# Input projection in four-step groups with seven block products instead of eight, and the convolution summed in PSUM

A Trainium2 kernel in raw Bass, reviewed for correctness before it was run.

## The reference

~~~python
import numpy as np
import jax
import jax.numpy as jnp
def _softmax(x, axis=-1):
    return jax.nn.softmax(x, axis=axis)
def _gelu(x):
    return jax.nn.gelu(x, approximate=True)
def _silu(x):
    return jax.nn.silu(x)
def _sigmoid(x):
    return jax.nn.sigmoid(x)
def _layernorm(x, axis=-1, eps=1e-05):
    m = jnp.mean(x, axis=axis, keepdims=True)
    v = jnp.var(x, axis=axis, keepdims=True)
    return (x - m) / jnp.sqrt(v + eps)
def _scatter_add(tgt, idx, src, axis=0):
    return tgt.at[idx].add(src)
def _segment_sum(src, seg, n):
    return jax.ops.segment_sum(src, seg, n)
kernel_name = 'mk_cond_resid_d2_seqx_r4_ea204d'
def setup_inputs(seed: int=0):
    np.random.seed(seed)
    _w = jnp.asarray
    def _rec_inputs():
        import jax
        import jax.numpy as jnp
        _rk = jax.random.key(seed)
        x = -0.000125 + 0.9999 * jax.random.normal(jax.random.fold_in(_rk, 1), (16, 256, 512), jnp.float32)
        _lenS = 256 - jax.random.randint(jax.random.fold_in(_rk, 7), (16,), 0, max(1, 256 // 4) + 1, jnp.int32)
        _lenS2 = 256 - jax.random.randint(jax.random.fold_in(_rk, 8), (16,), 0, max(1, 256 // 4) + 1, jnp.int32)
        cond_2048 = 0.000782532 + 0.100527 * jax.random.normal(jax.random.fold_in(_rk, 11), (16, 512), jnp.float32)
        return (x, cond_2048)
    x, cond_2048 = _rec_inputs()
    def _L0_cond_setup():
        import jax, jax.numpy as jnp
        import numpy as np
        key = jax.random.key(seed)
        k1, k2 = jax.random.split(key)
        B, T, C, K = (4, 1024, 512, 4)
        x = jax.random.normal(k1, (B, T, C), dtype=jnp.float32)
        w = jax.random.normal(k2, (K, 1, C), dtype=jnp.float32) * 0.1
        return {'x': x, 'w': w}
    _L0_cond_all = _L0_cond_setup()
    _L0_cond_in = {k: v for k, v in _L0_cond_all.items() if k in ()}
    del _L0_cond_all
    def _L1_cond_setup():
        import jax, jax.numpy as jnp
        import numpy as np
        B, T, D = (16, 128, 512)
        key = jax.random.key(seed)
        k0, k1, k2, k3 = jax.random.split(key, 4)
        scale = 1.0 / np.sqrt(D)
        return {'initial_state': jax.random.normal(k0, (B, D), jnp.float32), 'inputs': jax.random.normal(k1, (B, T, D), jnp.float32), 'W_ih': jax.random.normal(k2, (D, 3 * D), jnp.float32) * scale, 'W_hh': jax.random.normal(k3, (D, 3 * D), jnp.float32) * scale, 'b_ih': jnp.zeros((3 * D,), jnp.float32), 'b_hh': jnp.zeros((3 * D,), jnp.float32)}
    _L1_cond_all = _L1_cond_setup()
    _L1_cond_in = {k: v for k, v in _L1_cond_all.items() if k in ('W_ih', 'W_hh', 'b_ih', 'b_hh')}
    del _L1_cond_all
    return {'x': x, 'cond_2048': cond_2048, 'L1_cond_W_ih': _L1_cond_in['W_ih'], 'L1_cond_W_hh': _L1_cond_in['W_hh'], 'L1_cond_b_ih': _L1_cond_in['b_ih'], 'L1_cond_b_hh': _L1_cond_in['b_hh']}
def reference(x, cond_2048, L1_cond_W_ih, L1_cond_W_hh, L1_cond_b_ih, L1_cond_b_hh):
    import jax
    import jax.numpy as jnp
    def _L0_cond_ref(x, w):
        import jax, jax.numpy as jnp
        import numpy as np
        K = w.shape[0]
        C = x.shape[-1]
        y = jax.lax.conv_general_dilated(x, w, window_strides=(1,), padding=[(K - 1, 0)], dimension_numbers=('NHC', 'HIO', 'NHC'), feature_group_count=C)
        return y
    def _L1_cond_ref(initial_state, inputs, W_ih, W_hh, b_ih, b_hh):
        import jax, jax.numpy as jnp
        import numpy as np
        B, T, D = (16, 128, 512)
        def cell(h, x):
            gi = x @ W_ih + b_ih
            gh = h @ W_hh + b_hh
            i_r, i_z, i_n = jnp.split(gi, 3, axis=-1)
            h_r, h_z, h_n = jnp.split(gh, 3, axis=-1)
            r = jax.nn.sigmoid(i_r + h_r)
            z = jax.nn.sigmoid(i_z + h_z)
            n = jnp.tanh(i_n + r * h_n)
            h_new = (1.0 - z) * n + z * h
            return (h_new, h_new)
        xs = jnp.swapaxes(inputs, 0, 1)
        _, hs = jax.lax.scan(cell, initial_state, xs)
        return jnp.swapaxes(hs, 0, 1)
    x = x + _L0_cond_ref(x, cond_2048[:, None, :])
    x = x + _L1_cond_ref(cond_2048, x, L1_cond_W_ih, L1_cond_W_hh, L1_cond_b_ih, L1_cond_b_hh)
    return x
_drawn_inputs = setup_inputs
def setup_inputs(seed=0):
    import zlib
    import numpy as np
    out = dict(_drawn_inputs(seed))
    spreads = {'L1_cond_b_ih': (0.0, 0.1), 'L1_cond_b_hh': (0.0, 0.1)}
    factors = {}
    for name, (base, spread) in spreads.items():
        noise = np.random.default_rng([zlib.crc32(name.encode()), seed]).standard_normal(out[name].shape)
        drawn = base * np.exp(spread * noise) if base else spread * noise
        out[name] = jnp.asarray(drawn.astype(out[name].dtype))
    for name, factor in factors.items():
        out[name] = (out[name] * factor).astype(out[name].dtype)
    return out
~~~

## The kernel before

This version passed the check below.

~~~python
import concourse.bass as bass
from concourse import mybir
from contextlib import ExitStack
F32 = mybir.dt.float32
BF16 = mybir.dt.bfloat16
ALU = mybir.AluOpType
ACT = mybir.ActivationFunctionType
P = 128
J, C, D = 4, 4, 32
B, T, F = 16, 256, 512
K = 16
CB = C * B
H = 2
CH = C // H
HB = CH * B
G = 2 * CH
TB = 16
NB = T // TB
BANDED = range(1, C)
NQ = P // G
W2 = 2 * TB
LONG = [(a, min(a + W2, T)) for a in range(W2 + TB, T, W2)]
KEEP = 144
LAP = K - 1 + W2
QT = 4
NT = TB // QT
TAPS = 3 * K
FEW = 4
WARM = 6
LATE = 22
IDLE = {0: 5, 1: 3}
M2 = T // 2
RZ, IN, END = CH * D, 3 * CH * D, 4 * CH * D
Q = 3
THIN = 245
STORES = [(n * TB, (n + 1) * TB) for n in range(NB - 1)] + [(T - 16, T - 8), (T - 8, T - 2), (T - 2, T - 1)]
def build(nc, x, cond, w_ih, w_hh, b_ih, b_hh, out):
    assert J * D == P
    ctx = ExitStack()
    with ctx:
        def sb(name, shape, dt=F32):
            return ctx.enter_context(nc.sbuf_tensor(name, shape, dt))
        def pb(name, n=512):
            return ctx.enter_context(nc.psum_tensor(name, [P, n], F32))
        def sem(name):
            return ctx.enter_context(nc.semaphore(name))
        def halves(name):
            return [sem(f"{name}{f}") for f in range(H)]
        x1 = sb("x1", [P, C, KEEP * B])
        xs = sb("xs", [P, C, TB * B])
        xw = {c: sb(f"xw{c}", [P, NQ, 2, B]) for c in BANDED}
        tz = {c: sb(f"tz{c}", [P, NQ, G * K]) for c in BANDED}
        xb = [sb(f"xb{k}", [P, C, LAP * B]) for k in range(2)]
        cpad = sb("cpad", [P, C, TAPS])
        eye = sb("eye", [P, P])
        wih = sb("wih", [P, C, 3 * C, P])
        whh = sb("whh", [P, C, 4 * F])
        cnd = sb("cnd", [P, C, B])
        bih = sb("bih", [P, 3 * C])
        bhh = sb("bhh", [P, 3 * C])
        bcol = sb("bcol", [P, H, 4, CH])
        bc = sb("bc", [P, H, END])
        pre = sb("pre", [P, B])
        zeros = sb("zeros", [P, 512], BF16)
        gt = sb("gt", [P, H, G, D])
        gn = sb("gn", [P, 2, 2, H, CH, B, 2])
        rz = sb("rz", [P, H, 2, HB, 2])
        an = sb("an", [P, H, HB, 2])
        zcp = sb("zcp", [P, H, 2 * CH, B, 2])
        nzh = sb("nzh", [P, H, 2 * CH, B, 2])
        hp = sb("hp", [P, 2, 2 * C + 1, B, 2])
        pg = [[pb(f"pg{q}{f}") for f in range(H)] for q in range(Q)]
        pcv = [pb(f"pcv{q}") for q in range(2)]
        scratch = nc.dram_tensor("taps", (P, C, TAPS), F32)
        s_cnd = sem("s_cnd")
        s_small = sem("s_small")
        s_xs = sem("s_xs")
        s_wih = [sem(f"s_wih{c}") for c in range(C)]
        s_whh = [sem(f"s_whh{c}") for c in range(C)]
        s_whn = sem("s_whn")
        s_xw = {c: sem(f"s_xw{c}") for c in BANDED}
        s_xe = sem("s_xe")
        s_early = sem("s_early")
        s_xb = [[sem(f"s_xb{k}{c}") for c in range(C)] for k in range(len(LONG))]
        s_scr = sem("s_scr")
        s_tz = {c: sem(f"s_tz{c}") for c in BANDED}
        s_out = [sem(f"s_out{k}") for k in range(len(STORES))]
        s_zero = sem("s_zero")
        s_clear = sem("s_clear")
        s_cp = sem("s_cp")
        s_band = sem("s_band")
        s_bits = sem("s_bits")
        s_bcol = sem("s_bcol")
        s_bc = sem("s_bc")
        s_first = sem("s_first")
        s_eye = sem("s_eye")
        s_dg = sem("s_dg")
        s_c3 = sem("s_c3")
        s_ev = sem("s_ev")
        s_long = sem("s_long")
        s_cv = sem("s_cv")
        s_x1 = sem("s_x1")
        s_seed = halves("s_seed")
        s_gi = halves("s_gi")
        s_tin = halves("s_tin")
        s_gh = halves("s_gh")
        s_trz = halves("s_trz")
        s_tn = halves("s_tn")
        s_rz = halves("s_rz")
        s_zc = halves("s_zc")
        s_zh = halves("s_zh")
        s_an = halves("s_an")
        s_n = halves("s_n")
        s_h = halves("s_h")
        s_o = sem("s_o")
        s_last = sem("s_last")
        s_fin = halves("s_fin")
        block = ctx.enter_context(nc.Block())
        def h_of(t, c):
            return hp[:, (t + 1) % 2, 1:, :, 1].rearrange("p (c u) b -> p u c b", u=2)[:, 0, c]
        def diagonal(lag):
            return xb[0][:, :, :].rearrange("p c n -> p (c n)")[:, lag * P:(lag + 1) * P]
        def chunks(a):
            return a.rearrange("p (c b) -> p c b", b=B)
        def x1_of(c, a, b):
            return x1[:, c, a % KEEP * B:(a % KEEP + b - a) * B]
        def window(k):
            return xb[k % 2]
        def products(t):
            def until(t):
                n = C * (t + 1) if t <= THIN else C * (THIN + 1) + (C - 1) * (t - THIN)
                return 2 * H * C + min(n, H * C * (M2 - 2))
            return range(until(t - 1), until(t))
        def inputs(t):
            return range(t + 2, min(t + 3, T))
        def share(total, steps, t):
            a, b = steps
            return range(total * min(max(t - a, 0), b - a) // (b - a), total * min(max(t + 1 - a, 0), b - a) // (b - a))
        ROUNDS = {1: 4, 2: 6, 3: 9}
        TURNED = {1: (5, 7), 2: (7, 9), 3: (10, 12)}
        EARLY = (1, 12)
        SPANS = [(a - W2 - 4, a - 4) for a, _ in LONG]
        BAND = {1: 0, 2: 2, 3: 4}
        WINDOWS = {1: (1, 3), 2: (3, 5), 3: (5, 7)}
        PIECES = 4
        FIRST = [(lag, c) for lag in range(FEW) for c in range(C - 1)]
        REST = [(lag, c) for lag in range(K) for c in range(C - 1)]
        TAPPED = [(pair, lag) for pair in range(C // 2) for lag in range(K)]
        LEFT, WHOLE, RIGHT = 0, 1, 2
        LONGS = 3 * len(TAPPED)
        def arriving(k, c):
            at = SPANS[k][0] + K * (c // 2) - 3 * (c % 2)
            return (at - 3, at - 1) if k == c == 0 else (at - 6, at - 2)
        @block.sync
        def _(sp):
            def band(c, g):
                if c == BANDED[0] and g == 0:
                    sp.wait_ge(s_scr, 16)
                    sp.wait_ge(s_band, len(BANDED))
                sp.dma_start(tz[c][W2 * g:W2 * (g + 1), :, g * K:(g + 1) * K],
                             bass.AP(scratch, (g * C + c) * TAPS, [[1, W2], [G * C * TAPS, NQ], [1, K]])
                             ).then_inc(s_tz[c], 16)
            def load(c, q):
                i, g = divmod(q, G)
                sp.dma_start(xw[c][W2 * g:W2 * (g + 1), :, i, :],
                             x[:, c, TB * i * B:(TB * i + W2) * B].rearrange("(p e) (w b) -> e w p b", e=G, b=B)[g]
                             ).then_inc(s_xw[c], 16)
            def load_long(k, c, i):
                a, b = LONG[k]
                if i == c == k == 0:
                    sp.wait_ge(s_c3, 1)
                if i == c == 0 and k == 1:
                    sp.wait_ge(s_early, K)
                if i == 0 and k >= 2:
                    sp.wait_ge(s_long, LONGS * (k - 2) + 3 * K * (c // 2 + 1))
                n = (K - 1 + b - a) * B
                at, to = n * i // PIECES, n * (i + 1) // PIECES
                first = (a - K + 1) * B
                sp.dma_start(window(k)[:, c, at:to], x[:, c, first + at:first + to]).then_inc(s_xb[k][c], 16)
            def store(k, c):
                a, b = STORES[k]
                sp.wait_ge(s_o, b)
                sp.dma_start(out[:, c, a * B:b * B], x1_of(c, a, b)).then_inc(s_out[k], 16)
            sp.dma_start(cnd[:, :, :], cond).then_inc(s_cnd, 16)
            sp.dma_start(xs[:, :, :], x[:, :, 0:TB * B]).then_inc(s_xs, 16)
            for c in range(C):
                sp.dma_start(wih[:, c, :, :], w_ih[:, c, :, :]).then_inc(s_wih[c], 16)
            for c in range(C):
                sp.dma_start(whh[:, c, F:], w_hh[:, c, :]).then_inc(s_whh[c], 16)
            sp.wait_ge(s_whh[C - 2], 16)
            sp.dma_start(xb[1][:, 0, :], x[:, 0, B:(W2 + TB) * B]).then_inc(s_xe, 16)
            for t in range(T):
                sp.wait_ge(s_h[0], t + 1)
                for c in BANDED:
                    if t == BAND[c]:
                        for g in range(G):
                            band(c, g)
                    for q in share(2 * G, WINDOWS[c], t):
                        load(c, q)
                for k in range(len(LONG)):
                    for c in range(C):
                        for i in share(PIECES, arriving(k, c), t):
                            load_long(k, c, i)
                for k, (a, b) in enumerate(STORES[:NB - 1]):
                    for c in share(C, (b, b + C), t):
                        store(k, c)
                for k, (a, b) in enumerate(STORES[NB - 1:-1], NB - 1):
                    if b == t:
                        sp.wait_ge(s_o, b)
                        sp.dma_start(out[:, :, a * B:b * B], x1_of(slice(None), a, b)).then_inc(s_out[k], 16)
            a, b = STORES[-1]
            sp.wait_ge(s_o, b)
            sp.dma_start(out[:, :, a * B:b * B], x1_of(slice(None), a, b)).then_inc(s_out[len(STORES) - 1], 16)
            sp.wait_ge(s_o, T)
            sp.dma_start(out[:, 0:CH, (T - 1) * B:], x1_of(slice(0, CH), T - 1, T)).then_inc(s_fin[0], 16)
            sp.wait_ge(s_last, 1)
            sp.dma_start(out[:, CH:, (T - 1) * B:], x1_of(slice(CH, C), T - 1, T)).then_inc(s_fin[1], 16)
            for k in range(len(STORES)):
                sp.wait_ge(s_out[k], 16 * (C if k < NB - 1 else 1))
            for f in range(H):
                sp.wait_ge(s_fin[f], 16)
        @block.gpsimd
        def _(pool):
            pool.memset(cpad[:, :, :], 0.0).then_inc(s_cp, 1)
            pool.memset(eye[:, :], 1.0).then_inc(s_eye, 1)
            pool.wait_ge(s_eye, 1)
            pool.affine_select(eye[:, :], eye[:, :], [[-1, P]], ALU.is_equal, 0.0, base=0,
                               channel_multiplier=1).then_inc(s_eye, 1)
            pool.wait_ge(s_cnd, 16)
            pool.wait_ge(s_cp, 1)
            pool.tensor_copy(cpad[:, :, K:2 * K], cnd[:, :, :]).then_inc(s_cp, 1)
            pool.wait_ge(s_cp, 2)
            pool.tensor_scalar(cpad[:, :, 2 * K - 1:2 * K], cpad[:, :, 2 * K - 1:2 * K], 1.0, None,
                               ALU.add).then_inc(s_cp, 1)
            pool.memset(an[:, :, :, :], 0.0).then_inc(s_zero, 1)
            pool.memset(rz[:, :, :, :, :], 0.0).then_inc(s_zero, 1)
            pool.memset(zcp[:, :, :, :, :], 0.0).then_inc(s_zero, 1)
            pool.memset(nzh[:, :, :, :, :], 0.0).then_inc(s_zero, 1)
            pool.wait_ge(s_bc, H)
            for c in BANDED:
                pool.memset(tz[c][:, :, :], 0.0).then_inc(s_band, 1)
            def add_out(t):
                for f in range(H):
                    pool.wait_ge(s_h[f], t + 2)
                o = x1_of(slice(None), t, t + 1)
                pool.tensor_tensor(o, o, h_of(t, slice(None)), ALU.add).then_inc(s_o, 1)
            for t in range(T):
                for f in range(H):
                    pool.wait_ge(s_rz[f], t + 1)
                    pool.wait_ge(s_h[f], t + 1)
                    pool.tensor_tensor(nzh[:, f, ::2, :, 1], chunks(rz[:, f, 1, :, 1]),
                                       h_of(t - 1, slice(f * CH, (f + 1) * CH)),
                                       ALU.mult).then_inc(s_zh[f], 1)
                    if f == 0 and t:
                        add_out(t - 1)
            pool.wait_ge(s_h[0], T + 1)
            o = x1_of(slice(0, CH), T - 1, T)
            pool.tensor_tensor(o, o, h_of(T - 1, slice(0, CH)), ALU.add).then_inc(s_o, 1)
        @block.tensor
        def _(pe):
            def product(q):
                m, f, c = q // (H * C), q // C % H, q % C
                if m < 2 and f == 0:
                    pe.wait_ge(s_wih[c], 16)
                if m < 2 and c < C - 1:
                    pe.wait_ge(s_first, len(FIRST))
                if c == 0:
                    pe.wait_ge(s_seed[f], m + 1)
                    if FEW <= 2 * m < TB:
                        pe.wait_ge(s_first, len(FIRST) + len(REST))
                    elif TB <= 2 * m < LONG[0][0]:
                        pe.wait_ge(s_x1, NT * len(BANDED))
                        pe.wait_ge(s_early, K)
                    elif 2 * m >= LONG[0][0]:
                        pe.wait_ge(s_long, LONGS * sum(a <= 2 * m for a, _ in LONG))
                for j in range(J):
                    i = pe.matmul(pg[m % Q][f][D * j:D * (j + 1), RZ:END], x1_of(c, 2 * m, 2 * m + 2),
                                  wih[:, c, :, :].rearrange("p (g k) (j d) -> p j g k d", g=3, j=J)
                                  [:, j, :, f * CH:(f + 1) * CH],
                                  start=False, stop=True, skip_group_check=True)
                if c == C - 1:
                    i.then_inc(s_gi[f], 1)
            def recur(t, f, c):
                for j in range(J):
                    i = pe.matmul(pg[t // 2 % Q][f][D * j:D * (j + 1), 0:IN],
                                  hp[:, t % 2, 2 * c + 1 - t % 2:2 * c + 3 - t % 2, :, 1].rearrange("p u b -> p (u b)"),
                                  whh[:, c, 0:3 * F].rearrange("p (g j f n) -> p j f g n", g=3, j=J, f=H)[:, j, f],
                                  start=False, stop=True, skip_group_check=True)
                return i
            def recur_first(f, c):
                hh = hp[:, 0, 2 * c + 1:2 * c + 3, :, 1].rearrange("p u b -> p (u b)")
                for j in range(J):
                    o = pg[0][f][D * j:D * (j + 1), :]
                    pe.matmul(o[:, RZ:IN], hh,
                              whh[:, c, F:3 * F].rearrange("p (g j f n) -> p j f g n", g=2, j=J, f=H)[:, j, f],
                              start=False, stop=True, skip_group_check=True)
                    i = pe.matmul(o[:, 0:RZ], hh,
                                  whh[:, c, 3 * F:].rearrange("p (j f n) -> p j f n", j=J, f=H)[:, j, f],
                                  start=False, stop=True, skip_group_check=True)
                return i
            def turn(c, r):
                k = c - BANDED[0]
                if r == 0:
                    pe.wait_ge(s_xw[c], 128)
                    pe.wait_ge(s_tz[c], 64)
                    if k >= 2:
                        pe.wait_ge(s_x1, NT * (k - 1))
                for j in range(J):
                    i = pe.matmul(pcv[k % 2][D * j:D * (j + 1), r * G * K:(r + 1) * G * K],
                                  xw[c][:, j * NQ // J + r, :, :].rearrange("p i b -> p (i b)"),
                                  tz[c][:, j * NQ // J + r, :], start=True, stop=True)
                if r == NQ // J - 1:
                    i.then_inc(s_cv, 1)
            def tap(lag, w, begin=False):
                return pe.matmul(pcv[0][:, lag * B:TB * B], w, xs[:, C - 1, 0:(TB - lag) * B],
                                 start=begin, stop=lag == K - 1, skip_group_check=True)
            pe.wait_ge(s_clear, 1)
            for q in range(Q):
                for f in range(H):
                    pe.matmul(pg[q][f][:, :], zeros[:, 0:P], zeros[:, :], start=True, stop=True).then_inc(s_bits, 1)
            for _ in range(WARM):
                pe.matmul(pcv[0][:, :], zeros[:, 0:P], zeros[:, :], start=True, stop=True)
            pe.wait_ge(s_xs, 16)
            pe.wait_ge(s_eye, 2)
            tap(0, eye[:, :], True)
            for lag in range(K):
                pe.wait_ge(s_dg, lag + 1)
                i = tap(lag, diagonal(lag))
            i.then_inc(s_c3, 1)
            for c in range(C):
                if c == C - 1:
                    pe.wait_ge(s_ev, 1)
                for m in range(2):
                    for f in range(H):
                        product((m * H + f) * C + c)
            pe.wait_ge(s_tin[0], 1)
            pe.wait_ge(s_tin[1], 1)
            for f in range(H):
                pe.wait_ge(s_h[f], 1)
            for c in range(C):
                pe.wait_ge(s_whh[c], 16)
                if c < C - 1:
                    pe.wait_ge(s_whn, c + 1)
                for f in range(H):
                    if c < C - 1:
                        recur(0, f, c)
                    else:
                        recur_first(f, c).then_inc(s_gh[f], 1)
                for _ in range(IDLE.get(c, 0)):
                    pe.matmul(pcv[0][:, :], zeros[:, 0:P], zeros[:, :], start=True, stop=True)
            pe.wait_ge(s_whn, C)
            for q in products(0):
                product(q)
            for t in range(1, T):
                m = t // 2
                pe.wait_ge(s_h[0], t + 1)
                recur(t, 0, 0)
                recur(t, 0, 1)
                if t % 2 == 0:
                    pe.wait_ge(s_tin[1], m + 1)
                recur(t, 1, 0)
                pe.wait_ge(s_h[1], t + 1)
                recur(t, 0, 2)
                recur(t, 0, 3).then_inc(s_gh[0], 1)
                recur(t, 1, 1)
                recur(t, 1, 2)
                recur(t, 1, 3).then_inc(s_gh[1], 1)
                if t % 2:
                    pe.wait_ge(s_tin[0], min(m + 2, M2))
                for c in range(C):
                    for q in products(t)[c:c + 1]:
                        product(q)
                    for e, at in ROUNDS.items():
                        for r in range(2 * c, 2 * c + 2):
                            if t == at:
                                turn(e, r)
        @block.scalar
        def _(act):
            def seed(m, f):
                if m < Q:
                    act.wait_ge(s_bits, 2 * Q)
                    act.wait_ge(s_bc, H)
                else:
                    act.wait_ge(s_tn[f], 2 * (m - Q) + 2)
                act.activation(pg[m % Q][f][:, 0:END], bc[:, f, :], ACT.Copy).then_inc(s_seed[f], 1)
            act.dma_start(bih[:, :], b_ih).then_inc(s_small, 16)
            act.dma_start(bhh[:, :], b_hh).then_inc(s_small, 16)
            act.wait_ge(s_cp, 3)
            act.dma_start(scratch[:, :, :], cpad[:, :, :]).then_inc(s_scr, 16)
            act.wait_ge(s_eye, 2)
            act.wait_ge(s_cnd, 16)
            for lag in range(K):
                act.activation(diagonal(lag), eye[:, :], ACT.Copy, scale=cnd[:, C - 1, K - 1 - lag:K - lag]).then_inc(s_dg, 1)
            for m in range(Q):
                for f in range(H):
                    seed(m, f)
            act.wait_ge(s_c3, 1)
            act.activation(x1[:, C - 1, 0:TB * B], pcv[0][:, 0:TB * B], ACT.Copy).then_inc(s_ev, 1)
            act.activation(pre[:, :], cnd[:, 0, :], ACT.Sigmoid)
            for c in range(C):
                act.wait_ge(s_whh[c], 16)
                act.activation(whh[:, c, 0:F], whh[:, c, 3 * F:], ACT.Copy).then_inc(s_whn, 1)
            act.wait_ge(s_zero, 4)
            for t in range(T):
                u = slice(t % 2 * B, (t % 2 + 1) * B)
                for f in range(H):
                    act.wait_ge(s_trz[f], t + 1)
                    act.activation(rz[:, f, :, :, 1].rearrange("p g (c b) -> p (g c) b", b=B), gt[:, f, :, u],
                                   ACT.Sigmoid).then_inc(s_rz[f], 1)
                    act.activation(zcp[:, f, ::2, :, 1], gt[:, f, CH:, u],
                                   ACT.Sigmoid, scale=-1.0).then_inc(s_zc[f], 1)
                    act.wait_ge(s_an[f], t + 1)
                    act.activation(nzh[:, f, ::2, :, 0], chunks(an[:, f, :, 1]), ACT.Tanh).then_inc(s_n[f], 1)
                if t % 2 and t // 2 + Q < M2:
                    for f in range(H):
                        seed(t // 2 + Q, f)
        @block.vector
        def _(dve):
            def first(q):
                lag, c = FIRST[q]
                if lag:
                    dve.wait_ge(s_first, q - (C - 1) + 1)
                a, b = lag, FEW
                o = x1[:, c, a * B:b * B]
                dve.scalar_tensor_tensor(o, xs[:, c, (a - lag) * B:(b - lag) * B], cnd[:, c, K - 1 - lag:K - lag],
                                         o if lag else xs[:, c, a * B:b * B], ALU.mult, ALU.add).then_inc(s_first, 1)
            def rest(q):
                lag, c = REST[q]
                if lag:
                    dve.wait_ge(s_first, len(FIRST) + q - (C - 1) + 1)
                a, b = max(FEW, lag), TB
                o = x1[:, c, a * B:b * B]
                dve.scalar_tensor_tensor(o, xs[:, c, (a - lag) * B:(b - lag) * B], cnd[:, c, K - 1 - lag:K - lag],
                                         o if lag else xs[:, c, a * B:b * B], ALU.mult, ALU.add).then_inc(s_first, 1)
            def long(k, i, part):
                pair, lag = TAPPED[i]
                c = 2 * pair + (part != WHOLE)
                a, b = LONG[k]
                half = (b - a) // 2 * B
                lo, hi = {LEFT: (0, half), WHOLE: (0, 2 * half), RIGHT: (half, 2 * half)}[part]
                if lag == 0:
                    dve.wait_ge(s_xb[k][c], 16 * PIECES)
                if i == 0 and part == LEFT and b > KEEP:
                    for n in range(max(a - KEEP, 0) // TB, (b - 1 - KEEP) // TB + 1):
                        dve.wait_ge(s_out[n], 16 * C)
                if lag:
                    dve.wait_ge(s_long, LONGS * k + 3 * (i - 1) + part + 1)
                o, xx = x1_of(c, a, b)[:, lo:hi], window(k)
                now = xx[:, c, (K - 1) * B + lo:(K - 1) * B + hi]
                dve.scalar_tensor_tensor(o, xx[:, c, (K - 1 - lag) * B + lo:(K - 1 - lag) * B + hi],
                                         cnd[:, c, K - 1 - lag:K - lag],
                                         o if lag else now, ALU.mult, ALU.add).then_inc(s_long, 1)
            def tapped(t):
                return [(k, t - at) for k, (at, to) in enumerate(SPANS) if at <= t < to]
            def early(lag):
                if lag:
                    dve.wait_ge(s_early, lag)
                else:
                    dve.wait_ge(s_xe, 16)
                o, xx, n = x1_of(0, TB, TB + W2), xb[1], W2 * B
                dve.scalar_tensor_tensor(o, xx[:, 0, (K - 1 - lag) * B:(K - 1 - lag) * B + n],
                                         cnd[:, 0, K - 1 - lag:K - lag],
                                         o if lag else xx[:, 0, (K - 1) * B:(K - 1) * B + n],
                                         ALU.mult, ALU.add).then_inc(s_early, 1)
            def spread(c, q):
                k = c - BANDED[0]
                if q == 0:
                    dve.wait_ge(s_cv, k + 1)
                lo, hi = K - 1 - q * QT, K - 1 - q * QT - QT
                cols = pcv[k % 2][:, :].rearrange("p (d s) -> p s d", s=K)[:, lo:(hi if hi >= 0 else None):-1, :]
                o = x1[:, c, TB * B:(TB + W2) * B].rearrange("p (i t b) -> p t i b", i=2, b=B)[:, q * QT:(q + 1) * QT]
                dve.transpose(o, cols).then_inc(s_x1, 1)
            def transpose_in(m, f):
                dve.wait_ge(s_gi[f], m + 1)
                dve.transpose(gn[:, m % 2, :, f, :, :, 1].rearrange("p u c b -> p c u b"),
                              pg[m % Q][f][:, IN:END]).then_inc(s_tin[f], 1)
            def transpose_rz(t, f):
                dve.wait_ge(s_gh[f], t + 1)
                dve.transpose(gt[:, f, :, :].rearrange("p c r -> p (c r)"),
                              pg[t // 2 % Q][f][:, RZ:IN]).then_inc(s_trz[f], 1)
            def transpose_n(t, f):
                dve.transpose(gn[:, t // 2 % 2, :, f, :, :, 0].rearrange("p u c b -> p c u b"),
                              pg[t // 2 % Q][f][:, 0:RZ]).then_inc(s_tn[f], 1)
            def scan_n(t, f):
                dve.wait_ge(s_rz[f], t + 1)
                dve.wait_ge(s_tn[f], t + 1)
                dve.wait_ge(s_tin[f], t // 2 + 1)
                dve.tensor_tensor_scan(an[:, f].rearrange("p n s -> p (n s)"),
                                       rz[:, f, 0].rearrange("p n s -> p (n s)"),
                                       gn[:, t // 2 % 2, t % 2, f].rearrange("p c b s -> p (c b s)"),
                                       0.0, ALU.mult, ALU.add).then_inc(s_an[f], 1)
            def scan_h(t, f):
                dve.wait_ge(s_n[f], t + 1)
                dve.wait_ge(s_zh[f], t + 1)
                dve.wait_ge(s_zc[f], t + 1)
                if t > 1:
                    dve.wait_ge(s_o, t - 1)
                a, n = 2 * f * CH + 1, 2 * CH - 1
                dve.tensor_tensor_scan(hp[:, (t + 1) % 2, a:a + n].rearrange("p c b s -> p (c b s)"),
                                       zcp[:, f, 0:n].rearrange("p c b s -> p (c b s)"),
                                       nzh[:, f, 0:n].rearrange("p c b s -> p (c b s)"),
                                       0.0, ALU.mult, ALU.add).then_inc(s_h[f], 1)
            dve.memset(zeros[:, :], 0.0).then_inc(s_clear, 1)
            dve.memset(hp[:, :, :, :, :], 0.0).then_inc(s_clear, 1)
            dve.wait_ge(s_cnd, 16)
            dve.wait_ge(s_clear, 2)
            for f in range(H):
                dve.tensor_copy(h_of(-1, slice(f * CH, (f + 1) * CH)),
                                cnd[:, f * CH:(f + 1) * CH, :]).then_inc(s_h[f], 1)
            dve.wait_ge(s_small, 32)
            dve.tensor_copy(bcol[:, :, 3, :], bih[:, 2 * C:].rearrange("p (f k) -> p f k", f=H)).then_inc(s_bcol, 1)
            dve.tensor_copy(bcol[:, :, 0, :], bhh[:, 2 * C:].rearrange("p (f k) -> p f k", f=H)).then_inc(s_bcol, 1)
            for g in range(2):
                dve.tensor_tensor(bcol[:, :, 1 + g, :], bih[:, g * C:(g + 1) * C].rearrange("p (f k) -> p f k", f=H),
                                  bhh[:, g * C:(g + 1) * C].rearrange("p (f k) -> p f k", f=H),
                                  ALU.add).then_inc(s_bcol, 1)
            dve.wait_ge(s_bcol, 4)
            for f in range(H):
                dve.transpose(bc[:, f, :].rearrange("p (k d) -> p k d", d=D),
                              bcol[:, f].rearrange("p s k -> p (s k)").unsqueeze(2).to_broadcast([P, 4 * CH, D])
                              ).then_inc(s_bc, 1)
            dve.wait_ge(s_xs, 16)
            for q in range(len(FIRST)):
                first(q)
            for q in range(len(REST) - LATE):
                rest(q)
            dve.wait_ge(s_zero, 4)
            transpose_in(0, 0)
            transpose_in(0, 1)
            for q in range(len(REST) - LATE, len(REST)):
                rest(q)
            for t in range(T):
                transpose_rz(t, 0)
                transpose_n(t, 0)
                for i in inputs(t):
                    transpose_in(i // H, i % H)
                scan_n(t, 0)
                transpose_rz(t, 1)
                transpose_n(t, 1)
                scan_h(t, 0)
                scan_n(t, 1)
                for k, i in tapped(t):
                    long(k, i, LEFT)
                scan_h(t, 1)
                for k, i in tapped(t):
                    long(k, i, WHOLE)
                    long(k, i, RIGHT)
                for c, steps in TURNED.items():
                    for q in share(NT, steps, t):
                        spread(c, q)
                for lag in share(K, EARLY, t):
                    early(lag)
            dve.wait_ge(s_h[1], T + 1)
            o = x1_of(slice(CH, C), T - 1, T)
            dve.tensor_tensor(o, o, h_of(T - 1, slice(CH, C)), ALU.add).then_inc(s_last, 1)
    return nc
def kernel(x, cond_2048, L1_cond_W_ih, L1_cond_W_hh, L1_cond_b_ih, L1_cond_b_hh):
    import numpy as np
    import concourse.bacc as bacc
    from concourse.bass_utils import run_bass_kernel_spmd
    def rows(a):
        return np.ascontiguousarray(np.asarray(a).reshape(J, C, D, -1).transpose(0, 2, 1, 3).reshape(P, C, -1))
    def bias(b):
        return np.ascontiguousarray(np.asarray(b).reshape(3, J, C, D).transpose(1, 3, 0, 2).reshape(P, 3 * C))
    w_ih = rows(L1_cond_W_ih).reshape(P, C, 3, J, C, D).transpose(0, 1, 2, 4, 3, 5).reshape(P, C, 3 * C, P)
    arrays = {
        "x": rows(np.asarray(x).transpose(2, 1, 0).reshape(F, T * B)),
        "cond": rows(np.asarray(cond_2048).T),
        "w_ih": np.ascontiguousarray(w_ih),
        "w_hh": rows(L1_cond_W_hh),
        "b_ih": bias(L1_cond_b_ih),
        "b_hh": bias(L1_cond_b_hh),
    }
    nc = bacc.Bacc("TRN2", target_bir_lowering=False, num_devices=1)
    args = [nc.dram_tensor(n, a.shape, F32, kind="ExternalInput").ap() for n, a in arrays.items()]
    out = nc.dram_tensor("out", (P, C, T * B), F32, kind="ExternalOutput").ap()
    build(nc, *args, out)
    r = run_bass_kernel_spmd(nc, [arrays], core_ids=[0])
    got = r.results[0]["out"].reshape(J, D, C, T, B).transpose(4, 3, 0, 2, 1)
    return np.ascontiguousarray(got.reshape(B, T, F))
~~~

## The change

From time step 32 on, the GRU's input projection is computed for two blocks of two steps at once with the Winograd form of Strassen's scheme, so that a 2×2 block product costs seven block matmuls. Pool forms the weight differences once and the input sums for every group. PE accumulates the shared products in one PSUM bank, and ACT copies the partial sums out as seeds for the gate banks. The late convolution now sums its taps in the other spare PSUM bank and writes `x1` only at the last tap, two steps earlier than before, so the groups find their inputs ready.

~~~diff
--- before.py
+++ after.py
@@ -31,9 +31,13 @@
 IDLE = {0: 5, 1: 3}
 M2 = T // 2
 RZ, IN, END = CH * D, 3 * CH * D, 4 * CH * D
 Q = 3
-THIN = 245
+FAST = 8
+M0 = 2 * FAST
+LAST = T // 4 - 1
+FORM = (12, 24)
+PREPARE = 6
 STORES = [(n * TB, (n + 1) * TB) for n in range(NB - 1)] + [(T - 16, T - 8), (T - 8, T - 2), (T - 2, T - 1)]
 def build(nc, x, cond, w_ih, w_hh, b_ih, b_hh, out):
     assert J * D == P
     ctx = ExitStack()
@@ -61,8 +65,17 @@
         bcol = sb("bcol", [P, H, 4, CH])
         bc = sb("bc", [P, H, END])
         pre = sb("pre", [P, B])
         zeros = sb("zeros", [P, 512], BF16)
+        wt = sb("wt", [P, 4, CH, 6, P])
+        sx = sb("sx", [P, 2, 4, CH, 2 * B])
+        base = sb("base", [P, END + IN])
+        delta = sb("delta", [P, IN])
+        e27 = sb("e27", [P, 2, IN])
+        e4 = sb("e4", [P, IN])
+        q21 = sb("q21", [P, END])
+        q12 = sb("q12", [P, END])
+        q22 = sb("q22", [P, END])
         gt = sb("gt", [P, H, G, D])
         gn = sb("gn", [P, 2, 2, H, CH, B, 2])
         rz = sb("rz", [P, H, 2, HB, 2])
         an = sb("an", [P, H, HB, 2])
@@ -111,8 +124,21 @@
         s_zh = halves("s_zh")
         s_an = halves("s_an")
         s_n = halves("s_n")
         s_h = halves("s_h")
+        s_prep = sem("s_prep")
+        s_wt = sem("s_wt")
+        s_sx = sem("s_sx")
+        s_open = sem("s_open")
+        s_base = sem("s_base")
+        s_p1 = sem("s_p1")
+        s_p67 = sem("s_p67")
+        s_p5 = sem("s_p5")
+        s_e27 = sem("s_e27")
+        s_e4 = sem("s_e4")
+        s_q21 = sem("s_q21")
+        s_q12 = sem("s_q12")
+        s_q22 = sem("s_q22")
         s_o = sem("s_o")
         s_last = sem("s_last")
         s_fin = halves("s_fin")
         block = ctx.enter_context(nc.Block())
@@ -126,32 +152,36 @@
             return x1[:, c, a % KEEP * B:(a % KEEP + b - a) * B]
         def window(k):
             return xb[k % 2]
         def products(t):
-            def until(t):
-                n = C * (t + 1) if t <= THIN else C * (THIN + 1) + (C - 1) * (t - THIN)
-                return 2 * H * C + min(n, H * C * (M2 - 2))
-            return range(until(t - 1), until(t))
+            return range(min(2 * H * C + C * t, H * C * M0), min(2 * H * C + C * (t + 1), H * C * M0))
+        stage, total = pcv
         def inputs(t):
             return range(t + 2, min(t + 3, T))
         def share(total, steps, t):
             a, b = steps
             return range(total * min(max(t - a, 0), b - a) // (b - a), total * min(max(t + 1 - a, 0), b - a) // (b - a))
         ROUNDS = {1: 4, 2: 6, 3: 9}
         TURNED = {1: (5, 7), 2: (7, 9), 3: (10, 12)}
         EARLY = (1, 12)
-        SPANS = [(a - W2 - 4, a - 4) for a, _ in LONG]
+        SPANS = [(a - W2 - 6, a - 6) for a, _ in LONG]
         BAND = {1: 0, 2: 2, 3: 4}
         WINDOWS = {1: (1, 3), 2: (3, 5), 3: (5, 7)}
         PIECES = 4
         FIRST = [(lag, c) for lag in range(FEW) for c in range(C - 1)]
         REST = [(lag, c) for lag in range(K) for c in range(C - 1)]
-        TAPPED = [(pair, lag) for pair in range(C // 2) for lag in range(K)]
-        LEFT, WHOLE, RIGHT = 0, 1, 2
-        LONGS = 3 * len(TAPPED)
+        EVERY = [(lag, c) for c in range(C) for lag in range(K)]
+        LEFT, RIGHT, WHOLE = 0, 1, 2
+        LONGS = 3 * W2
         def arriving(k, c):
-            at = SPANS[k][0] + K * (c // 2) - 3 * (c % 2)
+            at = SPANS[k][0] + W2 // C * c
             return (at - 3, at - 1) if k == c == 0 else (at - 6, at - 2)
+        def convolved(t):
+            return LONGS * sum(a <= t for a, _ in LONG)
+        def block_of(m, c):
+            return x1_of(slice(CH * c, CH * (c + 1)), 2 * m, 2 * m + 2)
+        def ready(g):
+            return FAST <= g <= LAST
         @block.sync
         def _(sp):
             def band(c, g):
                 if c == BANDED[0] and g == 0:
@@ -171,9 +201,9 @@
                     sp.wait_ge(s_c3, 1)
                 if i == c == 0 and k == 1:
                     sp.wait_ge(s_early, K)
                 if i == 0 and k >= 2:
-                    sp.wait_ge(s_long, LONGS * (k - 2) + 3 * K * (c // 2 + 1))
+                    sp.wait_ge(s_long, LONGS * (k - 2) + W2 // C * 3 * (c + 1))
                 n = (K - 1 + b - a) * B
                 at, to = n * i // PIECES, n * (i + 1) // PIECES
                 first = (a - K + 1) * B
                 sp.dma_start(window(k)[:, c, at:to], x[:, c, first + at:first + to]).then_inc(s_xb[k][c], 16)
@@ -243,9 +273,72 @@
                 for f in range(H):
                     pool.wait_ge(s_h[f], t + 2)
                 o = x1_of(slice(None), t, t + 1)
                 pool.tensor_tensor(o, o, h_of(t, slice(None)), ALU.add).then_inc(s_o, 1)
+            def prepare(n):
+                if n == 0:
+                    pool.memset(base[:, END:], 0.0).then_inc(s_prep, 1)
+                    pool.tensor_copy(base[:, 0:END], bc[:, 0, :]).then_inc(s_prep, 1)
+                elif n == 1:
+                    pool.tensor_copy(q21[:, 0:RZ], bc[:, 0, 0:RZ]).then_inc(s_prep, 1)
+                    pool.tensor_copy(q12[:, 0:RZ], bc[:, 1, 0:RZ]).then_inc(s_prep, 1)
+                elif n == 2:
+                    pool.tensor_copy(q22[:, 0:RZ], bc[:, 1, 0:RZ]).then_inc(s_prep, 1)
+                elif n == 3:
+                    pool.tensor_tensor(delta[:, :], bc[:, 1, RZ:END], bc[:, 0, RZ:END], ALU.subtract).then_inc(s_prep, 1)
+            def weights(n):
+                i, g = divmod(n, 3)
+                if i >= 2:
+                    pool.wait_ge(s_wt, 3 * (i - 2) + g + 1 if i == 2 else 3 * 2 + g + 1)
+                def part(c, f):
+                    return wih[:, CH * c:CH * (c + 1), C * g + CH * f:C * g + CH * (f + 1), :]
+                def form(i):
+                    return wt[:, i, :, CH * g:CH * (g + 1), :]
+                a, b = [(part(0, 1), part(0, 0)), (part(1, 1), part(0, 1)),
+                        (part(1, 1), form(0)), (part(1, 0), form(2))][i]
+                pool.tensor_tensor(form(i), a, b, ALU.subtract).then_inc(s_wt, 1)
+            def mixed(g, i):
+                n = 4 * (g - FAST)
+                into = sx[:, g % 2]
+                if i == 0:
+                    pool.wait_ge(s_long, convolved(4 * g))
+                    pool.tensor_tensor(into[:, 2], block_of(2 * g, 0), block_of(2 * g + 1, 0),
+                                       ALU.subtract).then_inc(s_sx, 1)
+                elif i == 1:
+                    pool.tensor_tensor(into[:, 0], block_of(2 * g + 1, 0), block_of(2 * g + 1, 1),
+                                       ALU.add).then_inc(s_sx, 1)
+                elif i == 2:
+                    pool.wait_ge(s_sx, n + 2)
+                    pool.tensor_tensor(into[:, 1], into[:, 0], block_of(2 * g, 0), ALU.subtract).then_inc(s_sx, 1)
+                elif i == 3:
+                    pool.wait_ge(s_sx, n + 3)
+                    pool.tensor_tensor(into[:, 3], block_of(2 * g, 1), into[:, 1], ALU.subtract).then_inc(s_sx, 1)
+            def between(t):
+                pool.wait_ge(s_h[1], t + 1)
+                r, g = t % 4, t // 4 + 1
+                prepare(t - PREPARE)
+                if FORM[0] <= t < FORM[1]:
+                    weights(t - FORM[0])
+                if r == 3 and ready(g + 1):
+                    mixed(g + 1, 0)
+                if not ready(g):
+                    return
+                n = g - FAST + 1
+                if r == 0:
+                    mixed(g, 1)
+                    mixed(g, 2)
+                elif r == 1:
+                    mixed(g, 3)
+                    pool.wait_ge(s_e27, n)
+                    pool.tensor_tensor(q21[:, RZ:END], e27[:, 0, :], e27[:, 1, :], ALU.add).then_inc(s_q21, 1)
+                elif r == 2:
+                    pool.wait_ge(s_e4, n)
+                    pool.tensor_tensor(q12[:, RZ:END], e4[:, :], delta[:, :], ALU.add).then_inc(s_q12, 1)
+                    pool.wait_ge(s_q12, n)
+                    pool.tensor_tensor(q22[:, RZ:END], q12[:, RZ:END], e27[:, 1, :], ALU.add).then_inc(s_q22, 1)
             for t in range(T):
+                if t:
+                    between(t)
                 for f in range(H):
                     pool.wait_ge(s_rz[f], t + 1)
                     pool.wait_ge(s_h[f], t + 1)
                     pool.tensor_tensor(nzh[:, f, ::2, :, 1], chunks(rz[:, f, 1, :, 1]),
@@ -270,17 +363,87 @@
                         pe.wait_ge(s_first, len(FIRST) + len(REST))
                     elif TB <= 2 * m < LONG[0][0]:
                         pe.wait_ge(s_x1, NT * len(BANDED))
                         pe.wait_ge(s_early, K)
-                    elif 2 * m >= LONG[0][0]:
-                        pe.wait_ge(s_long, LONGS * sum(a <= 2 * m for a, _ in LONG))
                 for j in range(J):
                     i = pe.matmul(pg[m % Q][f][D * j:D * (j + 1), RZ:END], x1_of(c, 2 * m, 2 * m + 2),
                                   wih[:, c, :, :].rearrange("p (g k) (j d) -> p j g k d", g=3, j=J)
                                   [:, j, :, f * CH:(f + 1) * CH],
                                   start=False, stop=True, skip_group_check=True)
                 if c == C - 1:
                     i.then_inc(s_gi[f], 1)
+            def p1(g):
+                pe.wait_ge(s_base, g - FAST + 1)
+                if 4 * g >= LONG[0][0]:
+                    pe.wait_ge(s_long, convolved(4 * g))
+                else:
+                    pe.wait_ge(s_x1, NT * len(BANDED))
+                    pe.wait_ge(s_early, K)
+                for c in range(CH):
+                    i = times(stage, RZ, x1_of(c, 4 * g, 4 * g + 2), c, 0)
+                i.then_inc(s_p1, 1)
+            def times(out, at, left, c, f, part=slice(0, CH)):
+                for j in range(J):
+                    i = pe.matmul(out[D * j:D * (j + 1), at:at + IN].rearrange("p (g k d) -> p g k d", g=3, d=D)[:, :, part, :],
+                                  left,
+                                  wih[:, c, :, :].rearrange("p (g f k) (j d) -> p j f g k d", g=3, f=H, j=J)
+                                  [:, j, f, :, part, :],
+                                  start=False, stop=True, skip_group_check=True)
+                return i
+            def times_formed(out, at, left, n, c, part=slice(0, CH)):
+                for j in range(J):
+                    i = pe.matmul(out[D * j:D * (j + 1), at:at + IN].rearrange("p (g k d) -> p g k d", g=3, d=D)[:, :, part, :],
+                                  left,
+                                  wt[:, n, c, :, :].rearrange("p (g k) (j d) -> p j g k d", g=3, j=J)
+                                  [:, j, :, part, :],
+                                  start=False, stop=True, skip_group_check=True)
+                return i
+            def p2(g, c, part):
+                pe.wait_ge(s_seed[0], 2 * g + 1)
+                return times(pg[2 * g % Q][0], RZ, x1_of(CH + c, 4 * g, 4 * g + 2), CH + c, 0, part)
+            def p3(g):
+                pe.wait_ge(s_seed[1], 2 * g + 1)
+                pe.wait_ge(s_sx, 4 * (g - FAST) + 4)
+                for c in range(CH):
+                    i = times(pg[2 * g % Q][1], RZ, sx[:, g % 2, 3, c, :], CH + c, 1)
+                i.then_inc(s_gi[1], 1)
+            def p4(g, c, part):
+                pe.wait_ge(s_seed[0], 2 * g + 2)
+                return times_formed(pg[(2 * g + 1) % Q][0], RZ, x1_of(CH + c, 4 * g + 2, 4 * g + 4), 3, c, part)
+            def p5(g):
+                pe.wait_ge(s_e27, g - FAST + 1)
+                for c in range(CH):
+                    i = times_formed(stage, RZ, sx[:, g % 2, 0, c, :], 0, c)
+                i.then_inc(s_p5, 1)
+            def p6(g):
+                pe.wait_ge(s_seed[0], 2 * g + 1)
+                pe.wait_ge(s_sx, 4 * (g - FAST) + 3)
+                for c in range(CH):
+                    times_formed(stage, RZ, sx[:, g % 2, 1, c, :], 2, c)
+            def p7(g, c):
+                pe.wait_ge(s_base, g - FAST + 1)
+                pe.wait_ge(s_sx, 4 * (g - FAST) + 1)
+                return times_formed(stage, END, sx[:, g % 2, 2, c, :], 1, c)
+            ALL, FRONT, BACK = slice(0, CH), slice(0, 1), slice(1, CH)
+            def group(t):
+                r, g = t % 4, t // 4 + 1
+                if r == 0 and ready(g):
+                    p6(g)
+                    p7(g, 1).then_inc(s_p67, 1)
+                    p2(g, 0, FRONT)
+                if r == 1 and ready(g):
+                    p5(g)
+                    p2(g, 0, BACK)
+                    p2(g, 1, ALL).then_inc(s_gi[0], 1)
+                if r == 2 and ready(g):
+                    p4(g, 0, ALL)
+                    p4(g, 1, FRONT)
+                    p3(g)
+                if r == 3 and ready(g):
+                    p4(g, 1, BACK).then_inc(s_gi[0], 1)
+                if r == 3 and ready(g + 1):
+                    p7(g + 1, 0)
+                    p1(g + 1)
             def recur(t, f, c):
                 for j in range(J):
                     i = pe.matmul(pg[t // 2 % Q][f][D * j:D * (j + 1), 0:IN],
                                   hp[:, t % 2, 2 * c + 1 - t % 2:2 * c + 3 - t % 2, :, 1].rearrange("p u b -> p (u b)"),
@@ -373,8 +536,14 @@
                     for e, at in ROUNDS.items():
                         for r in range(2 * c, 2 * c + 2):
                             if t == at:
                                 turn(e, r)
+                if t == FORM[0]:
+                    pe.wait_ge(s_x1, NT * len(BANDED))
+                    pe.matmul(stage[:, :], zeros[:, 0:P], zeros[:, :], start=True, stop=True).then_inc(s_open, 1)
+                if t == 4 * FAST - 5:
+                    pe.wait_ge(s_wt, 12)
+                group(t)
         @block.scalar
         def _(act):
             def seed(m, f):
                 if m < Q:
@@ -382,8 +551,36 @@
                     act.wait_ge(s_bc, H)
                 else:
                     act.wait_ge(s_tn[f], 2 * (m - Q) + 2)
                 act.activation(pg[m % Q][f][:, 0:END], bc[:, f, :], ACT.Copy).then_inc(s_seed[f], 1)
+            def fill(m, f, source):
+                act.wait_ge(s_tn[f], 2 * (m - Q) + 2)
+                act.activation(pg[m % Q][f][:, 0:END], source, ACT.Copy).then_inc(s_seed[f], 1)
+            def staged(t):
+                r, g = t % 4, t // 4 + 1
+                n = g - FAST + 1
+                if r == 0 and ready(g):
+                    act.wait_ge(s_p1, n)
+                    fill(2 * g, 0, stage[:, 0:END])
+                if r == 0 and ready(g - 1):
+                    act.wait_ge(s_q22, n - 1)
+                    fill(2 * g - 1, 1, q22[:, :])
+                if r == 1 and ready(g):
+                    act.wait_ge(s_p67, n)
+                    act.activation(e27[:, :, :].rearrange("p s n -> p (s n)"), stage[:, RZ:END + IN],
+                                   ACT.Copy).then_inc(s_e27, 1)
+                if r == 2 and ready(g):
+                    act.wait_ge(s_p5, n)
+                    act.activation(e4[:, :], stage[:, RZ:END], ACT.Copy).then_inc(s_e4, 1)
+                    act.wait_ge(s_q21, n)
+                    fill(2 * g + 1, 0, q21[:, :])
+                    act.wait_ge(s_q12, n)
+                    fill(2 * g, 1, q12[:, :])
+                if r == 3 and ready(g + 1):
+                    if g + 1 == FAST:
+                        act.wait_ge(s_open, 1)
+                        act.wait_ge(s_prep, 6)
+                    act.activation(stage[:, 0:END + IN], base[:, :], ACT.Copy).then_inc(s_base, 1)
             act.dma_start(bih[:, :], b_ih).then_inc(s_small, 16)
             act.dma_start(bhh[:, :], b_hh).then_inc(s_small, 16)
             act.wait_ge(s_cp, 3)
             act.dma_start(scratch[:, :, :], cpad[:, :, :]).then_inc(s_scr, 16)
@@ -410,11 +607,12 @@
                     act.activation(zcp[:, f, ::2, :, 1], gt[:, f, CH:, u],
                                    ACT.Sigmoid, scale=-1.0).then_inc(s_zc[f], 1)
                     act.wait_ge(s_an[f], t + 1)
                     act.activation(nzh[:, f, ::2, :, 0], chunks(an[:, f, :, 1]), ACT.Tanh).then_inc(s_n[f], 1)
-                if t % 2 and t // 2 + Q < M2:
+                if t % 2 and t // 2 + Q < M0:
                     for f in range(H):
                         seed(t // 2 + Q, f)
+                staged(t + 1)
         @block.vector
         def _(dve):
             def first(q):
                 lag, c = FIRST[q]
@@ -432,25 +630,25 @@
                 o = x1[:, c, a * B:b * B]
                 dve.scalar_tensor_tensor(o, xs[:, c, (a - lag) * B:(b - lag) * B], cnd[:, c, K - 1 - lag:K - lag],
                                          o if lag else xs[:, c, a * B:b * B], ALU.mult, ALU.add).then_inc(s_first, 1)
             def long(k, i, part):
-                pair, lag = TAPPED[i]
-                c = 2 * pair + (part != WHOLE)
+                lag, c = EVERY[2 * i + (part == WHOLE)]
                 a, b = LONG[k]
-                half = (b - a) // 2 * B
-                lo, hi = {LEFT: (0, half), WHOLE: (0, 2 * half), RIGHT: (half, 2 * half)}[part]
-                if lag == 0:
+                n = (b - a) * B
+                lo, hi = {LEFT: (0, n // 2), RIGHT: (n // 2, n), WHOLE: (0, n)}[part]
+                if lag == 0 and part == LEFT:
                     dve.wait_ge(s_xb[k][c], 16 * PIECES)
                 if i == 0 and part == LEFT and b > KEEP:
                     for n in range(max(a - KEEP, 0) // TB, (b - 1 - KEEP) // TB + 1):
                         dve.wait_ge(s_out[n], 16 * C)
                 if lag:
-                    dve.wait_ge(s_long, LONGS * k + 3 * (i - 1) + part + 1)
-                o, xx = x1_of(c, a, b)[:, lo:hi], window(k)
+                    dve.wait_ge(s_long, LONGS * k + 3 * i + (2 if part == WHOLE else 0))
+                xx, sums = window(k), total[:, lo:hi]
                 now = xx[:, c, (K - 1) * B + lo:(K - 1) * B + hi]
-                dve.scalar_tensor_tensor(o, xx[:, c, (K - 1 - lag) * B + lo:(K - 1 - lag) * B + hi],
+                dve.scalar_tensor_tensor(x1_of(c, a, b)[:, lo:hi] if lag == K - 1 else sums,
+                                         xx[:, c, (K - 1 - lag) * B + lo:(K - 1 - lag) * B + hi],
                                          cnd[:, c, K - 1 - lag:K - lag],
-                                         o if lag else now, ALU.mult, ALU.add).then_inc(s_long, 1)
+                                         sums if lag else now, ALU.mult, ALU.add).then_inc(s_long, 1)
             def tapped(t):
                 return [(k, t - at) for k, (at, to) in enumerate(SPANS) if at <= t < to]
             def early(lag):
                 if lag:
@@ -470,9 +668,14 @@
                 cols = pcv[k % 2][:, :].rearrange("p (d s) -> p s d", s=K)[:, lo:(hi if hi >= 0 else None):-1, :]
                 o = x1[:, c, TB * B:(TB + W2) * B].rearrange("p (i t b) -> p t i b", i=2, b=B)[:, q * QT:(q + 1) * QT]
                 dve.transpose(o, cols).then_inc(s_x1, 1)
             def transpose_in(m, f):
-                dve.wait_ge(s_gi[f], m + 1)
+                if f == 0 or m < M0:
+                    dve.wait_ge(s_gi[f], m + 1)
+                elif m % 2 == 0:
+                    dve.wait_ge(s_gi[f], M0 + (m - M0) // 2 + 1)
+                else:
+                    dve.wait_ge(s_seed[f], m + 1)
                 dve.transpose(gn[:, m % 2, :, f, :, :, 1].rearrange("p u c b -> p c u b"),
                               pg[m % Q][f][:, IN:END]).then_inc(s_tin[f], 1)
             def transpose_rz(t, f):
                 dve.wait_ge(s_gh[f], t + 1)
@@ -542,10 +745,10 @@
                 for k, i in tapped(t):
                     long(k, i, LEFT)
                 scan_h(t, 1)
                 for k, i in tapped(t):
+                    long(k, i, RIGHT)
                     long(k, i, WHOLE)
-                    long(k, i, RIGHT)
                 for c, steps in TURNED.items():
                     for q in share(NT, steps, t):
                         spread(c, q)
                 for lag in share(K, EARLY, t):
~~~

## The check

The check is the build for the chip, then a run in the instruction-level simulator with its race detector on. The run must end, and the outputs must be finite and agree with the reference within bounds. The ways it can end:

A. it passes
B. a data race: two accesses to the same memory (SBUF, PSUM or DRAM) that nothing orders, a PSUM bank conflict among them
C. a semaphore race: a wait that different increments can meet, or an increment or clear that is not ordered with a wait and can change what the wait sees
D. deadlock or hang: instructions wait on each other for ever, whether the build finds the cycle, the simulator stops, or the run times out
E. NaN or inf turns up in an output or on the way
F. wrong values: finite, but they differ from the reference by more than the check allows
G. a read of memory that was never written or still holds another tile's data, or an access out of bounds
H. the build refuses the kernel: no space, an operand or instruction that the hardware rules do not allow, or a check of the builder such as low-precision accumulation
I. the chip stops the program with an error

## The review, before the run

**Algebra.** `form(0..3)` are B12−B11, B22−B12, B22−T1 and B21−T2. `mixed` gives S3, S1, S2 and S4.
- The bank of f=0, even block, holds bias + P1, and `p2` completes it.
- `q21` = bias0+P1+P6+P7, and `p4` adds A22·(B21−T2).
- `q12` = bias0+P1+P6+P5+delta, and `p3` completes it.
- `q22` = `q12`+P7 is already complete.

These are the four Winograd outputs. `form(3)` carries the negated T4, so an addition is right. The extra fp32 rounding is small.

**`stage` (pcv[0]).** The last `spread` read is ordered by `pe.wait_ge(s_x1, NT * len(BANDED))` at t=12. The full-bank `start=True` matmul there sets every written-bit. The Trainium skill's PSUM page says ACT writes leave those bits alone, so later `start=False` products add to ACT's data. PE and ACT then alternate:
- base → `s_base` → p7(g,0) and p1 → `s_p1` → fill.
- `s_seed[0]`≥2g+1 → p6 and p7(g,1) → `s_p67` → e27.
- `s_e27` → p5 → `s_p5` → e4 → next base.

No two engines hold the bank at once.

**`total` (pcv[1]).** PE last writes it at t=6, and `spread` reads it at t=7 and 8. `long` starts at t=10 on the same engine. Within a channel, LEFT and RIGHT wait for 96k+3i and WHOLE for 96k+3i+2, which matches the program order LEFT, RIGHT, WHOLE.

The doubtful place is lag 0 of the next channel, which overwrites what the last WHOLE reads and has no `s_long` wait. LEFT follows `scan_h(t,0)`, whose `s_n` wait depends on ACT, which waited on `scan_n(t,0)`. DVE issues that scan after the previous step's WHOLE, so the order is closed.

**Counts.**
- `s_gi[0]`: 16, then two per group. After p2 it is 2g+1 and after p4 2g+2, as `transpose_in` expects.
- `s_gi[1]`: 16+(g−8)+1 = g+9, equal to `M0 + (m - M0) // 2 + 1`. Odd blocks wait on `s_seed[1]`≥m+1.
- `s_seed[0]` and `s_seed[1]` are each filled in block order.
- `s_prep` 2+2+1+1=6. `s_wt` 12 by t=23, needed at t=27. `s_sx` four per group, never out of order.
- `s_q22` is waited at n−1 in the next group's step. The last is `staged(252)`, waiting 56 of 56.

**Deadlock.** For group g:
- ACT's fill at the end of step 4g−5 needs PE's group(4g−5).
- PE's p6 at 4g−4 needs that fill and Pool's start of 4g−4.
- ACT's longest wait is `s_q12`, at the end of 4g−3. It needs Pool's start of 4g−2, hence `scan_h(4g−3,1)`, for which ACT has already issued its work.
- `transpose_in(2g,1)` at 4g−1 comes after p3 at 4g−2.

Every edge points backwards in time.

**Reuse.** Fills wait for `s_tn`≥2(m−3)+2, the last reader of that bank. ACT waits `s_q21`, `s_q12` and `s_q22` before it rewrites `e27` and `e4`. Pool rewrites the q buffers only after a later ACT signal. `sx` is double buffered and returns eight steps later behind `s_h[1]`.

**Convolution timing.** SPANS ends at a−6, so the last tap runs at step a−7. Pool and PE need it at a−5 and wait `convolved(4g)`. Before step 48, `mixed` waits only for zero on `s_long`, but its `s_h[1]` wait follows `early` and `spread` on DVE. Window reuse waits 96(k−2)+24(c+1), exactly channel c's end. `x1` slots still wait on `s_out`. The short window (240–256) uses 256 columns.

**Space and shapes.** PSUM still has eight banks. New SBUF is about 34.6 kB per partition on about 173.0 kB, so 207.6 kB against 208 KiB (213.0 kB) usable by the SBUF page. It fits with about 5 kB to spare. Semaphores come to about 123. Matmul outputs viewed as [32,3,k,32] match the moving operand. Pool touches SBUF only.

**Least trust:** the SBUF total, then the stage handover.

Chances: A 84%, B 4%, C 1%, D 3%, E 1%, F 2%, G 1%, H 4%, I 0%.

Forecast: A.

## The result

The version passed the check. It also gave the right result on a Trainium2 chip.

## An earlier try

An earlier version of this change failed with a data race:

~~~text
PsumBankConflict: PSUM bank conflict (core 0): Activation READ(pcv0) and the earlier PE WRITE(pcv0) both use PSUM bank 6, partitions 0-31, and nothing orders them: the earlier instruction is PE instruction #1559 and engine Activation is only synchronized with PE instructions through #1558. Two engines may not access one 2048-byte PSUM bank within the same 32-partition quadrant at the same time, reads included and whether or not their bytes overlap (here partitions 0-31 on PE and 0-127 on Activation): the bank is one single-ported RAM per partition and the hardware does not arbitrate. On trn2 the NEFF runs to completion and NRT reports TRAINIUM_NC_ERROR_TYPE_PSUM_COLLISION (NRT_EXEC_COMPLETED_WITH_ERR, code 1004), a colliding read can return corrupted data and a colliding Activation or DVE write is mostly dropped; measured for every pairing of a PE write, an Activation read or write and a DVE read or write in one block, clean across quadrants and across banks. Order the two with a semaphore wait, or put them on different banks. (neuron-cc's scheduler fences such pairs, in a pass concourse does not run; Tile serializes the accesses to each PSUM bank.)
[cut]
~~~

From that version to this one:

~~~diff
--- before.py
+++ after.py
@@ -420,6 +420,7 @@
                 for c in range(CH):
                     times_formed(stage, RZ, sx[:, g % 2, 1, c, :], 2, c)
             def p7(g, c):
+                pe.wait_ge(s_base, g - FAST + 1)
                 pe.wait_ge(s_sx, 4 * (g - FAST) + 1)
                 return times_formed(stage, END, sx[:, g % 2, 2, c, :], 1, c)
             ALL, FRONT, BACK = slice(0, CH), slice(0, 1), slice(1, CH)
@@ -440,8 +441,8 @@
                 if r == 3 and ready(g):
                     p4(g, 1, BACK).then_inc(s_gi[0], 1)
                 if r == 3 and ready(g + 1):
+                    p7(g + 1, 0)
                     p1(g + 1)
-                    p7(g + 1, 0)
             def recur(t, f, c):
                 for j in range(J):
                     i = pe.matmul(pg[t // 2 % Q][f][D * j:D * (j + 1), 0:IN],
~~~

## Which parts matter

Each of these was run through the same check:

- the change without its part at lines 274 to 377 (from `elif 2 * m >= LONG[0][0]:`) of the kernel before: deadlocked ("DeadlockException: Deadlock detected! / simulate(): machine quiescent with 40 timeline(s) still parked — deadlock: /   core 0 I-14095: parked on SemWait { wait: SyncWait { sync_type: semaphore, id: 209, ant_name: Some("s_open"), wait_mode: sem_ge_imm, wait_value: Some(1), wait_reg: None }, receive_overhead_ns: 4 }")

## Why

**The `stage` bank (`pcv[0]`), PE against ACT.** The earlier try decides this place. There `group` ran `p1(g + 1)` and then `p7(g + 1, 0)`, while `s_p1` rose on the last matmul of `p1`. ACT waits on that count with `act.wait_ge(s_p1, n)` and then reads `stage[:, 0:END]`. `p7` writes other columns, from `END` on, but of the same bank.

The tool named exactly such a pair: an Activation read of `pcv0` against a PE write, with ACT synchronised only through the PE instruction before it. The partitions 0-31 on PE fit the `j = 0` matmul that opens `p7`. The other two ACT reads of `stage` do not fit, because `p6`/`p7(g, 1)` and `p5` are each followed on PE by `p2`, which writes a `pg` bank.

Now `p7(g + 1, 0)` comes first and `p1` last. The Trainium skill's PSUM page says that matmuls complete in program order, so `s_p1` covers both.

The swap made `p7` the first writer after ACT's `base` copy. It therefore needed its own `pe.wait_ge(s_base, g - FAST + 1)`, which only `p1` had before. Swapping without that line would leave `p7` waiting on Pool's `s_sx` alone, free to meet ACT's copy (not run). The rest of the chain alternates: `s_seed[0]` before `p6`, `s_p67` before `e27`, `s_e27` before `p5`, `s_p5` before `e4`, and `e4` before the next `base` through ACT's wait on `s_q12`, which Pool raises only after its own wait on `s_e4`.

**Written-bits of `stage`.** The last `turn` on this bank (round 7 at step 9) uses `start=True` on columns 448 to 511. By the same page such a matmul clears the bits of the whole bank in the quadrants it writes. Columns 0 to 447 are exactly those that `base` fills (`END + IN` = 448). Without the opening matmul at step 12, the first group's `p1` would overwrite the bias instead of adding to it, which would give wrong values (not run alone).

The run without the PE part removed this matmul together with its `s_open` increment. In code order, ACT reaches `act.wait_ge(s_open, 1)` in `staged(27)`, at the end of its step 26. PE should have raised `s_open` at its step 12, and no line was left to do it, so the wait stayed parked. That shows the handshake is live; it says nothing about the bits.

**Convolution against Pool.** `SPANS` now ends at `a - 6`. For `a` = 48 the last tap runs in DVE's step 41, and Pool's `between(43)` waits for `s_long` at 96. With the old `a - 4` the last tap would sit in DVE's step 43, after `scan_h(43, 0)`. That scan needs `s_zh[0]` at 44, which Pool raises only after `between(43)`. The two would wait for each other (not run).

**`total` (`pcv[1]`).** PE last writes it at step 6 and only DVE touches it afterwards. Within a step the order LEFT, RIGHT, WHOLE matches the counts 3i and 3i + 2.

**Counts.** `s_gi[0]` reaches 2g+1 after `p2` and 2g+2 after `p4`. `s_gi[1]` gains one per group, because the odd block in half 1 is complete when ACT fills it. `transpose_in` waits on `s_seed[f]` there. Waiting on `s_gi[1]` at m + 1 for every block could not work, since it ends at 16 + 56 = 72 and the last block would need 128 (not run).

**Not settled.** No run isolates the `s_base` wait in `p7`, the opening matmul, the shift of `SPANS` or the reuse of `sx`, `e27` and the `q` buffers. For these the pass shows that the present order holds, and reading the code supplies the reason.

## On a chip

A simulator pass alone leaves open whether the PSUM handovers and the reordered fp32 sums behave the same in silicon. Here the result states that the version also gave the right result on a Trainium2 chip, and nothing shown says how many runs or input seeds that covers.

## The review in hindsight

The forecast was right. The deciding step was the chain for `stage`: "base → `s_base` → p7(g,0) and p1 → `s_p1` → fill", closed with "No two engines hold the bank at once". It treated the whole bank as one resource, and the earlier try failed at just that handover. The review also listed "the stage handover" among the places of least trust.

One gap is real but cost nothing. The review did not say why `p7(g,0)` must stand before `p1`, nor that `s_p1` is safe only because it sits on the last PE write to the bank before the fill. Stating which instruction carries the increment, and what PE issues next, would have shown this link of the chain instead of asserting it. Likewise it gave the two-step slack of the convolution without showing that the old `SPANS` would make Pool and DVE wait for each other.

## What to carry to other kernels

When a PSUM bank passes from PE to another engine, put the signal on the last matmul that writes any column of the bank, and read which PE instruction follows it. Disjoint columns do not help: the earlier try raced on a bank whose columns did not overlap. After reordering producers, check which of them inherited its wait from the one that used to come first. Where accumulation starts on data written by ACT, check which matmul last set or cleared the written-bits of those columns.
